# A change to a kernel

A Trainium2 kernel in raw Bass. Each change is traced through the code before it is run; then its result is given, and at the end why.

## The inputs

The reference program's inputs, by name, type and shape:

~~~text
L0_attn_x: float32 [2, 1024, 128]
L0_attn_in_proj_w: float32 [512, 128]
L0_attn_conv_w: float32 [256, 1, 4]
L0_attn_conv_b: float32 [256]
L0_attn_x_proj_w: float32 [96, 256]
L0_attn_dt_proj_w: float32 [256, 64]
L0_attn_dt_proj_b: float32 [256]
L0_attn_A_log: float32 [256, 16]
L0_attn_Dp: float32 [256]
L0_attn_out_proj_w: float32 [128, 256]
L0_ffn_weight: float32 [128, 128]
L0_ffn_bias: float32 [128]
L1_attn_A_log: float32 [16]
L1_attn_B: float32 [16, 128]
L1_attn_C: float32 [128, 16]
L1_attn_D: float32 [128]
L1_attn_W_delta: float32 [128, 128]
L1_attn_b_delta: float32 [128]
L1_ffn_Wr: float32 [128, 8]
L1_ffn_norm_w: float32 [8, 128]
L1_ffn_Wg: float32 [8, 128, 256]
L1_ffn_Wu: float32 [8, 128, 256]
L1_ffn_Wd: float32 [8, 256, 128]
L1_ffn_f_norm: float32 [128]
L1_ffn_fWg: float32 [128, 64]
L1_ffn_fWu: float32 [128, 64]
L1_ffn_fWd: float32 [64, 128]
~~~

## The kernel

This version passes the check below. Parts that the changes do not touch are left out, as marked.

~~~python
from contextlib import ExitStack
import concourse.bass as bass
from concourse import mybir
F32 = mybir.dt.float32
F32R = mybir.dt.float32r
F16 = mybir.dt.float16
BF16 = mybir.dt.bfloat16
F8 = mybir.dt.float8e4
U32 = mybir.dt.uint32
ALU = mybir.AluOpType
ACT = mybir.ActivationFunctionType
AX = mybir.AxisListType
P = 128
BATCH, LENGTH = 2, 1024
TOKENS = BATCH * LENGTH
CHUNK = 512
BLOCKS = CHUNK // P
CHUNKS = TOKENS // CHUNK
PER_BATCH = LENGTH // CHUNK
HALVES = 2
INNER = HALVES * P
STATE = 16
RANK = 64
TAPS = 4
EXPERTS = 8
HIDDEN = 256
SIDE = 64
CAPACITY = 512
LN_EPS = 1e-5
RMS_EPS = 1e-6
RING = 4
STEPS = CHUNKS * STATE
LEAD = 2
GROUP = 3
NETS = EXPERTS + 1
EXP_LN = "natural_log_exp_and_others"
PARAMS = {
    "ident": P, "conv_w": HALVES * TAPS, "conv_b": HALVES, "dt_b": HALVES, "a_log": HALVES * STATE,
    "skip": HALVES, "in_x": HALVES * P, "in_res": INNER, "x_proj": HALVES * 96, "dt_proj": INNER,
    "out_proj": HALVES * P, "ffn_w": P, "ffn_b": P, "l1_b": STATE, "l1_c": P, "l1_d": 1, "l1_delta": P,
    "l1_delta_b": 1, "l1_a_log": 1, "router": EXPERTS, "norm_w": EXPERTS, "f_norm": 1,
    "side_g": SIDE, "side_u": SIDE, "side_d": P, "before": P, "index": EXPERTS,
}
AT, _n = {}, 0
for _k, _w in PARAMS.items():
    AT[_k] = (_n, _w)
    _n += _w
PARAM_COLS = _n
FIRST_COLS = AT["out_proj"][0]
STEP = tuple(range(STATE))
_PRE = tuple(at - STATE for at in (1.5, 1.5, 2, 2, 3, 4, 4, 4))
_TAIL = tuple(at + STATE for at in (1, 2, 2.5, 2.6, 3.5, 4, 4.1, 5.5, 6, 6.5, 7, 7, 7.5, 7.6, 8, 8.5))
_GATE = tuple(STATE + at for at in (8, 10.5, 13) for e in range(GROUP))
_UP = tuple(STATE + at + e * 0.5 + 0.5 for at in (8, 10.5, 13) for e in range(GROUP))
def _later(places, by):
    return tuple(at + by for at in places)
PLACES = {
    "sync": {"pre": _PRE, "step": STEP, "fin": (33,)},
    "tensor": {"pre": _PRE, "skip": (1,), "finish": _later(STEP, 1.5), "tail": _TAIL, "gate": _GATE, "up": _UP,
               "down": _later(_UP, 1)},
    "scalar": {"pre": _PRE, "step": _later(STEP, -LEAD), "tail": _TAIL, "gate": _GATE, "fin": (32.5, 33)},
    "gpsimd": {"du": (-8,), "step": _later(STEP, -LEAD), "tail": _TAIL},
    "vector": {"delta": (-10.5,), "step": STEP, "finish": _later(STEP, 1.5), "tail": _TAIL, "join": _later(_UP, 0.5),
               "accum": _later(_UP, 1.5), "fin": (32.5, 33)},
}
class Marks:
    def __init__(self, sem, names):
        self.sem, self.names = sem, names.split()
        assert len(set(self.names)) == len(self.names)
    def done(self, c, name):
        return c * len(self.names) + self.names.index(name) + 1
def build(nc, x_t, params, w_gate, w_up, w_down, bc_dram, out):
    with ExitStack() as ctx:
        def sb(name, shape, dt=F32):
            return ctx.enter_context(nc.sbuf_tensor(name, shape, dt))
        def bank(name):
            return ctx.enter_context(nc.psum_tensor(name, [P, 512], F32))
        def sem(name):
            return ctx.enter_context(nc.semaphore(name))
        par = sb("par", [P, PARAM_COLS])
        def par_of(name):
            a, w = AT[name]
            return par[:, a:a + w]
        ident = par_of("ident")
        conv_w, conv_b, dt_b = par_of("conv_w"), par_of("conv_b"), par_of("dt_b")
        skip = par_of("skip")
        in_x = par_of("in_x").rearrange("p (h m) -> p h m", h=HALVES)
        in_res = par_of("in_res")
# ... lines 89 to 103 left out
        before = sb("before", [P, P], BF16)
# ... lines 105 to 110 left out
        sp_relu = sb("sp_relu", [P, HALVES, CHUNK])
        acc = sb("acc", [P, BLOCKS, P])
        x1 = sb("x1", [P, BLOCKS, P])
        hn = x1
        conv_diag = sp_relu[:, :, :].rearrange("p h (k d) -> p h k d", k=TAPS)
        ffn_t, ffn_t2, ffn_t3, ffn_big = (acc[:, i, :] for i in range(4))
        w_loaded = {"wg": gelu[:, 0:2, :, :].rearrange("p r f (e n) -> p (r f e) n", n=HIDDEN),
                    "wu": hidden[:, :, :, :].rearrange("p r f (e n) -> p (r f e) n", n=HIDDEN)}
        l1_ln = l1_abs = gelu[:, 0, 0, :]
        l1_exp = gelu[:, 0, 1, :]
        l1_relu = gelu[:, 1, 0, :]
        l1_sp = l1_t = gelu[:, 1, 1, :]
        l1_step, l1_decay = gelu[0:STATE, 2, 0, :], gelu[0:STATE, 2, 1, :]
        l1_drive = hidden[0:STATE, 1, 0, :]
        u = sb("u", [P, HALVES, CHUNK])
        res_gate = sb("res_gate", [P, 2, HALVES, CHUNK])
        low = sb("low", [RANK + 2 * STATE, 2, CHUNK])
        sp_abs = sb("sp_abs", [P, HALVES, CHUNK])
        sp_exp = sb("sp_exp", [P, HALVES, CHUNK])
        sp_ln = sp_abs
        delta = sb("delta", [P, 2, HALVES, CHUNK])
        du = sb("du", [P, 2, HALVES, CHUNK])
        b_row = sb("b_row", [P, 2, 2, CHUNK])
        c_row = sb("c_row", [P, 2, 2, CHUNK])
        decay = sb("decay", [P, RING, HALVES, CHUNK])
        drive = sb("drive", [P, RING, HALVES, CHUNK])
        state, product = drive, decay
        carry = sb("carry", [P, HALVES, STATE])
        stats = sb("stats", [P, BLOCKS, 6])
        moments = sb("moments", [P, BLOCKS, 2])
        var_log = sb("var_log", [P, BLOCKS])
        rstd = sb("rstd", [P, BLOCKS])
        shift = sb("shift", [P, BLOCKS])
        x1_bias = sb("x1_bias", [P, BLOCKS, P])
        x1_q = sb("x1_q", [P, CHUNK], F8)
        ffn_out = sb("ffn_out", [P, BLOCKS, P], F16)
        r2 = x2 = x1_bias
        x2_t = sb("x2_t", [P, CHUNK])
        l1_state = sb("l1_state", [STATE, 2, CHUNK])
        mean_sq = sb("mean_sq", [P, BLOCKS])
        rms = sb("rms", [P, BLOCKS])
        rms_inv = sb("rms_inv", [P, BLOCKS])
        scale3 = sb("scale3", [P, BLOCKS])
# ... lines 154 to 186 left out
        ps_pre = bank("ps_pre")
        ps_y = [bank("ps_y0"), bank("ps_y1")]
        ps_g = [bank("ps_g0"), bank("ps_g1")]
        ps_u = [bank("ps_u0"), bank("ps_u1")]
# ... lines 191 to 196 left out
        loaded_down = sem("loaded_down")
        stored = sem("stored")
        pool_const = sem("pool_const")
        setup_dve = Marks(sem("setup_dve"), "diag zero skip_diag rate ones clip small_a clip_half half_a "
                          "big small mask diff mix cast before l1_diag side_g side_u")
        setup_act = Marks(sem("setup_act"), "a_exp l1_exp conv0 conv1")
        setup_pe = Marks(sem("setup_pe"), "conv0 conv1")
        split_dve = sem("split_dve")
        pre_pe = Marks(sem("pre_pe"), "conv0 conv1 res0 res1 low dt0 dt1")
        skip_pe = sem("skip_pe")
        pre_act = Marks(sem("pre_act"), "u0 u1 gate0 gate1 low abs0 relu0 abs1 relu1 exp0 exp1 ln0 ln1")
        pre_dve = Marks(sem("pre_dve"), "t0 a0 b0 t1 a1 b1 delta0 delta1")
        du_pool = sem("du_pool")
        rows_out = sem("rows_out")
        b_in = [sem(f"b_in{i}") for i in range(2)]
        c_in = [sem(f"c_in{i}") for i in range(2)]
        decay_act = sem("decay_act")
        drive_pool = sem("drive_pool")
        state_dve = sem("state_dve")
        carry_dve = sem("carry_dve")
        product_dve = sem("product_dve")
        y_pe = sem("y_pe")
        tail_pe = Marks(sem("tail_pe"), "r1 x1t ffn x2t dlt bx mean r3 hnt logits counts")
        tail_act = Marks(sem("tail_act"), "l1 rstd1 x1 x1q ffn l2 rstd2 x2 x2t abs exp ln relu step decay "
                         "l3 rstd3 l4 rms hn hnt hi x3 exps acc")
        tail_dve = Marks(sem("tail_dve"), "yg0 yg1 st1 mo1 sh1 r2 st2 mo2 sh2 t a b sp drive scan st3 mo3 vr msq sh3 inv s3 "
                         "f3 lo lg top cen tot tinv probs sort where wf p1 p2 picked late over kept w0 w wsum xw red psum pbef")
        tail_pool = Marks(sem("tail_pool"), "bias")
        gate_pe = sem("gate_pe")
        gelu_act = sem("gelu_act")
        up_pe = sem("up_pe")
        hidden_dve = sem("hidden_dve")
        down_pe = sem("down_pe")
        acc_dve = sem("acc_dve")
        fin_act = Marks(sem("fin_act"), "l rstd result")
        fin_dve = Marks(sem("fin_dve"), "st mo sh")
        def after(eng, marks, c, name):
            eng.wait_ge(marks.sem, marks.done(c, name))
        def tokens(c):
            return c // PER_BATCH, c % PER_BATCH * CHUNK
        def block_of(ap, j):
            return ap[:, j * P:(j + 1) * P]
        def blocks_of(ap):
            return ap.rearrange("p (j d) -> p j d", j=BLOCKS)
        def run(engine, **parts):
            order = sorted((STATE * c + at, c, i, k) for i, kind in enumerate(parts) for c in range(CHUNKS)
                           for k, at in enumerate(PLACES[engine][kind]))
            kinds = list(parts.values())
            for _, c, i, k in order:
                kinds[i](c, k)
        block = ctx.enter_context(nc.Block())
        @block.sync
        def _(sp):
            sp.dma_start(par[:, 0:FIRST_COLS], params[:, 0:FIRST_COLS]).then_inc(loaded_first, 16)
            for c in range(CHUNKS):
                b, t0 = tokens(c)
                sp.dma_start(x_in[:, b, TAPS - 1 + t0:TAPS - 1 + t0 + CHUNK],
                             x_t[:, c * CHUNK:(c + 1) * CHUNK]).then_inc(loaded_x[c], 16)
                if c == 0:
                    sp.dma_start(par[:, FIRST_COLS:], params[:, FIRST_COLS:]).then_inc(loaded_rest, 16)
            sp.dma_start(w_loaded["wg"], w_gate).then_inc(loaded_gate, 16)
            sp.dma_start(w_loaded["wu"], w_up).then_inc(loaded_up, 16)
            sp.dma_start(wd[:], w_down).then_inc(loaded_down, 16)
            def pair(m, ring, arrived, row, used):
                c, n = divmod(2 * m, STATE)
                if m >= 2:
                    sp.wait_ge(used, 2 * (m - 2) + 2)
                if n == 0:
                    sp.wait_ge(rows_out, 16 * (c + 1))
                sp.dma_start(ring[:, m % 2, :, :],
                             bc_dram[c % 2, None, row + n:row + n + 2, :].broadcast_to([P, 2, CHUNK])).then_inc(arrived[m % 2], 16)
            def pre(c, k):
                if k == 4:
                    after(sp, pre_act, c, "low")
                    if c >= 2:
                        for i in range(2):
                            sp.wait_ge(b_in[i], 16 * STATE // 4 * (c - 1))
                            sp.wait_ge(c_in[i], 16 * STATE // 4 * (c - 1))
                    sp.dma_start(bc_dram[c % 2], low[RANK:RANK + 2 * STATE, c % 2, :]).then_inc(rows_out, 16)
            def step(c, n):
                g = c * STATE + n
                if g == 0:
                    pair(0, b_row, b_in, 0, drive_pool)
                    pair(0, c_row, c_in, STATE, product_dve)
                    pair(1, b_row, b_in, 0, drive_pool)
                if g % 2 == 0:
                    if g + 2 < STEPS:
                        pair(g // 2 + 1, c_row, c_in, STATE, product_dve)
                    if g + 4 < STEPS:
                        pair(g // 2 + 2, b_row, b_in, 0, drive_pool)
            def fin(c, k):
                after(sp, fin_act, c, "result")
                sp.dma_start(out[c * CHUNK:(c + 1) * CHUNK, :].rearrange("(j t) d -> t j d", j=BLOCKS),
                             result[:, :, :]).then_inc(stored, 16)
            run("sync", pre=pre, step=step, fin=fin)
            sp.wait_ge(stored, 16 * CHUNKS)
        @block.tensor
        def _(pe):
            mm, turn = nc.tensor.matmul, nc.tensor.transpose
            def setup():
                after(pe, setup_dve, 0, "diag")
                for h in range(HALVES):
                    for k in range(TAPS):
                        last = mm(block_of(ps_y[h][:, :], k), in_x[:, h, :], conv_diag[:, h, k, :], start=True, stop=True)
                    last.then_inc(setup_pe.sem, 1)
            def pre(c, k):
                q = c % 2
                b, t0 = tokens(c)
                if k < 2:
                    if k == 1:
                        after(pe, pre_act, c, "u0")
                    elif c:
                        after(pe, pre_act, c - 1, "relu1")
                    else:
                        after(pe, setup_act, 0, "conv1")
                        after(pe, setup_dve, 0, "zero")
                    pe.wait_ge(loaded_x[c], 16)
                    for tap in range(TAPS):
                        last = mm(ps_pre[:, :], conv_proj[:, k, tap, :], x_in[:, b, t0 + tap:t0 + tap + CHUNK],
                                  start=(tap == 0), stop=(tap == TAPS - 1))
                elif k < 4:
                    after(pe, pre_act, c, ("u1", "gate0")[k - 2])
                    last = mm(ps_pre[:, :], block_of(in_res, k - 2), x_in[:, b, TAPS - 1 + t0:TAPS - 1 + t0 + CHUNK],
                              start=True, stop=True)
                elif k == 4:
                    after(pe, pre_act, c, "gate1")
                    for h in range(HALVES):
                        last = mm(ps_pre[0:RANK + 2 * STATE, :], x_proj[:, h, :], u[:, h, :],
                                  start=(h == 0), stop=(h == 1))
                elif k < 7:
                    h = k - 5
                    after(pe, pre_act, c, ("low", "relu0")[h])
                    last = mm(ps_pre[:, :], dt_proj[0:RANK, h * P:(h + 1) * P], low[0:RANK, q, :], start=True, stop=True)
                if k < 7:
                    last.then_inc(pre_pe.sem, 1)
            def skip_in(c, k):
                if c == 0:
                    after(pe, setup_dve, 0, "skip_diag")
                    after(pe, pre_act, 0, "u1")
                else:
                    after(pe, tail_dve, c - 1, "yg1")
                for h in range(HALVES):
                    last = mm(ps_y[h][:, :], skip_diag[:, h, :], u[:, h, :], start=True, stop=False)
                last.then_inc(skip_pe, 1)
            def finish(c, n):
                g = c * STATE + n
                pe.wait_ge(product_dve, g + 1)
                for h in range(HALVES):
                    last = mm(ps_y[h][:, :], ident, product[:, g % RING, h, :], start=False, stop=(n == STATE - 1))
                last.then_inc(y_pe, 1)
            def tail(c, k):
                q = c % 2
                b, t0 = tokens(c)
                if k == 0:
                    after(pe, tail_dve, c, "yg1")
                    if c:
                        pe.wait_ge(hidden_dve, 2 * NETS * c)
                        pe.wait_ge(gelu_act, 2 * NETS * c)
                    for j in range(BLOCKS):
                        t = TAPS - 1 + t0 + j * P
                        mm(block_of(ps_u[1][:, :], j), x_in[:, b, t:t + P], ident, start=True, stop=False)
                        for h in range(HALVES):
                            last = mm(block_of(ps_u[1][:, :], j), res_gate[:, q, h, j * P:(j + 1) * P], out_proj[:, h, :],
                                      start=False, stop=(h == 1))
                    last.then_inc(tail_pe.sem, 1)
                if k == 2:
                    after(pe, tail_act, c, "x1")
                    for j in range(BLOCKS):
                        last = turn(block_of(ps_g[1][:, :], j), x1[:, j, :], ident)
                    last.then_inc(tail_pe.sem, 1)
                if k == 3:
                    after(pe, tail_act, c, "x1q")
                    for j in range(BLOCKS):
                        last = mm(block_of(ps_u[0][:, :], j), x1_q[:, j * P:(j + 1) * P], ffn_q[:, :], start=True, stop=True)
                    last.then_inc(tail_pe.sem, 1)
                if k == 5:
                    after(pe, tail_act, c, "x2")
                    for j in range(BLOCKS):
                        last = turn(block_of(ps_g[0][:, :], j), x2[:, j, :], ident)
                    last.then_inc(tail_pe.sem, 1)
                if k == 6:
                    after(pe, tail_act, c, "x2t")
                    mm(ps_u[0][:, :], par_of("l1_delta"), x2_t[:, :], start=True, stop=True).then_inc(tail_pe.sem, 1)
                    mm(ps_u[1][0:STATE, :], par_of("l1_b"), x2_t[:, :], start=True, stop=True).then_inc(tail_pe.sem, 1)
                if k == 7:
                    after(pe, tail_dve, c, "sp")
                    mm(ps_g[1][0:STATE, :], mean_w[:, :], l1_sp[:, :], start=True, stop=True).then_inc(tail_pe.sem, 1)
                if k == 8:
                    after(pe, tail_dve, c, "scan")
                    for j in range(BLOCKS):
                        mm(block_of(ps_g[0][:, :], j), x2_t[:, j * P:(j + 1) * P], l1_diag[:, :], start=True, stop=False)
                        last = mm(block_of(ps_g[0][:, :], j), l1_state[:, q, j * P:(j + 1) * P],
                                  par_of("l1_c")[0:STATE, :], start=False, stop=True)
                    last.then_inc(tail_pe.sem, 1)
                if k == 11:
                    after(pe, tail_act, c, "hn")
                    for j in range(BLOCKS):
                        last = turn(block_of(ps_u[0][:, :], j), hn[:, j, :], ident)
                    last.then_inc(tail_pe.sem, 1)
                if k == 12:
                    after(pe, tail_act, c, "hnt")
                    for j in range(BLOCKS):
                        last = mm(ps_g[1][:, j * EXPERTS:(j + 1) * EXPERTS], hn_t[:, j * P:(j + 1) * P],
                                  par_of("router"), start=True, stop=True)
                    last.then_inc(tail_pe.sem, 1)
                if k == 14:
# ... lines 403 to 405 left out
                    for j in range(BLOCKS):
                        o = ps_acc[:, j * EXPERTS:(j + 1) * EXPERTS]
                        mm(o, before[:, :], picked[:, j, :], start=True, stop=False)
                        for i in range(j):
                            mm(o, ones[:, :], picked[:, i, :], start=False, stop=False)
                        last = mm(o, ones[:, :], picked_before[:, :], start=False, stop=True)
                    last.then_inc(tail_pe.sem, 1)
            def layer_in(banks, kind, e, f):
                for i, (wp, hp) in enumerate(((0, 0), (0, 1), (1, 0))):
                    last = mm(banks[f][:, :], w_in[kind][wp][:, e, f * P:(f + 1) * P], hn_parts[hp][:, :],
                              start=(i == 0), stop=(i == 2))
                return last
            def gate(c, e):
                m = NETS * c + e
                if e == 0:
# ... lines 421 to 426 left out
                if e == EXPERTS:
                    pe.wait_ge(gelu_act, 2 * m)
                    mm(ps_g[0][0:SIDE, :], side_g[:, :], hn_t[:, :], start=True, stop=True).then_inc(gate_pe, 2)
                    return
                for f in range(2):
                    if e:
                        pe.wait_ge(gelu_act, 2 * (m - 1) + f + 1)
                    layer_in(ps_g, "wg", e, f).then_inc(gate_pe, 1)
            def up(c, e):
                m = NETS * c + e
                if e == EXPERTS:
                    pe.wait_ge(hidden_dve, 2 * m)
                    mm(ps_u[0][0:SIDE, :], side_u[:, :], hn_t[:, :], start=True, stop=True).then_inc(up_pe, 2)
                    return
                for f in range(2):
                    if e:
                        pe.wait_ge(hidden_dve, 2 * (m - 1) + f + 1)
                    layer_in(ps_u, "wu", e, f).then_inc(up_pe, 1)
            def down(c, e):
                m = NETS * c + e
                pe.wait_ge(hidden_dve, 2 * m + 2)
                if e:
                    pe.wait_ge(acc_dve, m)
                else:
                    after(pe, tail_dve, c, "late")
                for j in range(BLOCKS):
                    for f in range(2 if e < EXPERTS else 1):
                        if e < EXPERTS:
                            last = mm(block_of(ps_acc[:, :], j), hidden[:, m % 2, f, j * P:(j + 1) * P], wd[:, e, f, :],
                                      start=(f == 0), stop=(f == 1))
                        else:
                            last = mm(block_of(ps_acc[:, :], j), hidden[0:SIDE, m % 2, 0, j * P:(j + 1) * P],
                                      par_of("side_d")[0:SIDE, :], start=True, stop=True)
                last.then_inc(down_pe, 1)
            setup()
            run("tensor", pre=pre, skip=skip_in, finish=finish, tail=tail, gate=gate, up=up, down=down)
        @block.scalar
        def _(act):
            def do(marks, out_, in_, func, **kw):
                nc.scalar.activation(out_, in_, func, **kw).then_inc(marks.sem, 1)
            def copy(marks, out_, in_, **kw):
                nc.scalar.copy(out_, in_, **kw).then_inc(marks.sem, 1)
            def setup():
                act.wait_ge(loaded_first, 16)
                act.wait_ge(pool_const, 3)
                do(setup_act, decay_rate[:, :, :], par_of("a_log").rearrange("p (h n) -> p h n", h=HALVES), ACT.Exp)
                act.wait_ge(loaded_rest, 16)
                do(setup_act, l1_rate[:, :], par_of("l1_a_log")[0:STATE, :], ACT.Exp)
                for h in range(HALVES):
                    after(act, setup_pe, 0, f"conv{h}")
                    copy(setup_act, conv_proj[:, h, :, :], ps_y[h][:, :].rearrange("p (k d) -> p k d", k=TAPS))
            def pre(c, k):
                q = c % 2
                if k < 2:
                    after(act, pre_pe, c, f"conv{k}")
                    if c and k == 0:
                        act.wait_ge(du_pool, c)
                        act.wait_ge(skip_pe, c)
                    do(pre_act, u[:, k, :], ps_pre[:, :], ACT.Silu, bias=conv_b[:, k:k + 1])
# ... lines 486 to 497 left out
                elif k < 7:
                    h = k - 5
                    after(act, pre_pe, c, f"dt{h}")
                    if c and h == 0:
                        after(act, pre_dve, c - 1, "delta1")
                    do(pre_act, sp_abs[:, h, :], ps_pre[:, :], ACT.Abs, bias=dt_b[:, h:h + 1])
                    do(pre_act, sp_relu[:, h, :], ps_pre[:, :], ACT.Relu, bias=dt_b[:, h:h + 1])
                else:
                    for h in range(HALVES):
                        after(act, pre_act, c, f"abs{h}")
                        do(pre_act, sp_exp[:, h, :], sp_abs[:, h, :], ACT.Exp, scale=-1.0)
                    for h in range(HALVES):
                        after(act, pre_act, c, f"exp{h}")
                        do(pre_act, sp_ln[:, h, :], sp_exp[:, h, :], ACT.Ln, bias=1.0)
            def step(c, n):
                g = c * STATE + n
                if n == 0:
                    after(act, pre_dve, c, "delta1")
                if g == 0:
                    after(act, setup_dve, 0, "rate")
                if g >= RING:
                    act.wait_ge(y_pe, g - RING + 1)
                for h in range(HALVES):
                    nc.scalar.activation(decay[:, g % RING, h, :], delta[:, c % 2, h, :], ACT.Exp,
                                         scale=decay_rate[:, h, n:n + 1]).then_inc(decay_act, 1)
            def rsqrt(marks, c, log, log_name, in_, eps_, out_):
                do(marks, log, in_, ACT.Ln, bias=eps_)
                after(act, marks, c, log_name)
                do(marks, out_, log, ACT.Exp, scale=-0.5)
            def normalise(marks, out_, of, scales, shifts):
                for j in range(BLOCKS):
                    last = nc.scalar.activation(out_[:, j, :], of(j), ACT.Identity,
                                                bias=shifts[:, j:j + 1], scale=scales[:, j:j + 1])
                last.then_inc(marks.sem, 1)
            def tail(c, k):
                if k == 1:
                    after(act, tail_dve, c, "mo1")
                    rsqrt(tail_act, c, var_log[:, :], "l1", moments[:, :, 1], eps[:, 0:1], rstd[:, :])
                if k == 2:
                    after(act, tail_dve, c, "sh1")
                    normalise(tail_act, x1, lambda j: block_of(ps_u[1][:, :], j), rstd, shift)
                if k == 3:
                    after(act, tail_pe, c, "x1t")
                    copy(tail_act, x1_q[:, :], ps_g[1][:, :], saturate=False)
                if k == 4:
                    after(act, tail_pe, c, "ffn")
                    copy(tail_act, ffn_out[:, :, :], blocks_of(ps_u[0][:, :]))
                    after(act, tail_dve, c, "mo2")
                    rsqrt(tail_act, c, var_log[:, :], "l2", moments[:, :, 1], eps[:, 0:1], rstd[:, :])
                if k == 5:
                    after(act, tail_dve, c, "sh2")
                    normalise(tail_act, x2, lambda j: r2[:, j, :], rstd, shift)
                if k == 6:
                    after(act, tail_pe, c, "x2t")
                    copy(tail_act, x2_t[:, :], ps_g[0][:, :])
                if k == 7:
                    after(act, tail_pe, c, "dlt")
                    do(tail_act, l1_abs, ps_u[0][:, :], ACT.Abs, bias=par_of("l1_delta_b"))
                    after(act, tail_act, c, "abs")
                    do(tail_act, l1_exp, l1_abs, ACT.Exp, scale=-1.0)
                    after(act, tail_act, c, "exp")
                    do(tail_act, l1_ln, l1_exp, ACT.Ln, bias=1.0)
                    do(tail_act, l1_relu, ps_u[0][:, :], ACT.Relu, bias=par_of("l1_delta_b"))
                if k == 8:
                    after(act, tail_pe, c, "mean")
                    copy(tail_act, l1_step, ps_g[1][0:STATE, :])
                    do(tail_act, l1_decay, ps_g[1][0:STATE, :], ACT.Exp, scale=l1_rate[:, :])
                if k == 9:
                    after(act, tail_dve, c, "mo3")
                    rsqrt(tail_act, c, var_log[:, :], "l3", moments[:, :, 1], eps[:, 0:1], rstd[:, :])
                if k == 10:
                    after(act, tail_dve, c, "msq")
                    rsqrt(tail_act, c, var_log[:, :], "l4", mean_sq[:, :], eps[:, 1:2], rms[:, :])
                if k == 11:
                    after(act, tail_dve, c, "f3")
                    normalise(tail_act, hn, lambda j: block_of(ps_g[0][:, :], j), scale3, shift3)
                if k == 12:
                    after(act, tail_pe, c, "hnt")
                    copy(tail_act, hn_t[:, :], ps_u[0][:, :])
                    copy(tail_act, hn_parts[0][:, :], ps_u[0][:, :])
                    normalise(tail_act, x3, lambda j: block_of(ps_g[0][:, :], j), rstd, shift)
                if k == 13:
                    after(act, tail_dve, c, "cen")
                    do(tail_act, exps[:, :, :], centred[:, :, :], ACT.Exp)
                if k == 15:
                    after(act, tail_dve, c, "xw")
                    if c:
                        after(act, fin_act, c - 1, "result")
                    for j in range(BLOCKS):
                        last = nc.scalar.mul(acc[:, j, :], x3[:, j, :], x_weight[:, j:j + 1])
                    last.then_inc(tail_act.sem, 1)
            def gate(c, e):
                m = NETS * c + e
                rows = P if e < EXPERTS else SIDE
                for f in range(2 if e < EXPERTS else 1):
                    inc = 1 if e < EXPERTS else 2
                    act.wait_ge(gate_pe, 2 * m + f + inc)
                    if m >= GROUP:
                        act.wait_ge(hidden_dve, 2 * (m - GROUP) + 2)
                    nc.scalar.activation(gelu[0:rows, m % GROUP, f, :], ps_g[f][0:rows, :], ACT.Gelu).then_inc(gelu_act, inc)
                if e % GROUP == GROUP - 1:
                    nc.scalar.preload_act_table_set(EXP_LN)
            def fin(c, k):
                if k == 0:
                    after(act, fin_dve, c, "mo")
                    rsqrt(fin_act, c, var_log4[:, :], "l", moments4[:, :, 1], eps[:, 0:1], rstd4[:, :])
                if k == 1:
                    after(act, fin_dve, c, "sh")
                    if c:
                        act.wait_ge(stored, 16 * c)
                    normalise(fin_act, result, lambda j: acc[:, j, :], rstd4, shift4)
            setup()
            run("scalar", pre=pre, step=step, tail=tail, gate=gate, fin=fin)
        @block.gpsimd
        def _(pool):
            nc.gpsimd.memset(eps[:, 0:1], LN_EPS).then_inc(pool_const, 1)
            nc.gpsimd.memset(mean_w[:, :], 1.0 / P).then_inc(pool_const, 1)
            nc.gpsimd.memset(eps[:, 1:2], RMS_EPS).then_inc(pool_const, 1)
            def make_du(c, k):
                after(pool, pre_dve, c, "delta1")
                if c >= 2:
                    pool.wait_ge(drive_pool, STATE * (c - 1))
                nc.gpsimd.tensor_tensor(du[:, c % 2, :, :], delta[:, c % 2, :, :], u[:, :, :], ALU.mult).then_inc(du_pool, 1)
            def step(c, n):
                g = c * STATE + n
                if n == 0:
                    pool.wait_ge(du_pool, c + 1)
                pool.wait_ge(b_in[g // 2 % 2], 16 * (g // 4 + 1))
                if g >= RING:
                    pool.wait_ge(product_dve, g - RING + 1)
                    cc, nn = divmod(g - RING, STATE)
                    if cc % PER_BATCH == 0:
                        pool.wait_ge(carry_dve, (cc // PER_BATCH) * STATE + nn + 1)
                nc.gpsimd.tensor_tensor(drive[:, g % RING, :, :], du[:, c % 2, :, :],
                                        b_row[:, g // 2 % 2, n % 2:n % 2 + 1, :].broadcast_to([P, HALVES, CHUNK]),
                                        ALU.mult).then_inc(drive_pool, 1)
            def tail(c, k):
                if k == 2:
                    after(pool, tail_act, c, "x1")
                    nc.gpsimd.tensor_tensor(x1_bias[:, :, :], x1[:, :, :],
                                            par_of("ffn_b")[:, None, :].broadcast_to([P, BLOCKS, P]),
                                            ALU.add).then_inc(tail_pool.sem, 1)
            run("gpsimd", du=make_du, step=step, tail=tail)
        @block.vector
        def _(dve):
            v = nc.vector
            def do(marks, ins):
                ins.then_inc(marks.sem, 1)
            def own(marks, c, name):
                dve.wait_ge(marks.sem, marks.done(c, name))
            def setup():
                dve.wait_ge(loaded_first, 16)
                for h in range(HALVES):
                    for k in range(TAPS):
                        i = h * TAPS + k
                        last = v.tensor_scalar(conv_diag[:, h, k, :], ident, conv_w[:, i:i + 1], None, ALU.mult)
                do(setup_dve, last)
                do(setup_dve, v.memset(x_in[:, :, 0:TAPS - 1], 0.0))
                for h in range(HALVES):
                    last = v.tensor_scalar(skip_diag[:, h, :], ident, skip[:, h:h + 1], None, ALU.mult)
                do(setup_dve, last)
                dve.wait_ge(loaded_rest, 16)
                after(dve, setup_act, 0, "l1_exp")
                v.tensor_scalar(l1_rate[:, :], l1_rate[:, :], -1.0, None, ALU.mult)
# ... lines 662 to 665 left out
                own(setup_dve, 0, "clip")
                do(setup_dve, v.tensor_copy(ffn_small[:, :], ffn_t[:, :], saturate=False))
                do(setup_dve, v.tensor_scalar(ffn_t2[:, :], w, 448.0, -448.0, ALU.min, ALU.max))
                own(setup_dve, 0, "clip_half")
                do(setup_dve, v.tensor_scalar(ffn_half[:, :], ffn_t2[:, :], 0.5, None, ALU.mult, saturate=False))
                own(setup_dve, 0, "half_a")
                do(setup_dve, v.tensor_scalar(ffn_big[:, :], ffn_half[:, :], 2.0, None, ALU.mult))
# ... lines 673 to 678 left out
                own(setup_dve, 0, "mix")
                do(setup_dve, v.tensor_tensor(ffn_q[:, :], ffn_t3[:, :], ffn_t[:, :], ALU.add))
                do(setup_dve, v.tensor_copy(before[:, :], par_of("before")))
                do(setup_dve, v.scalar_tensor_tensor(l1_diag[:, :], ident, par_of("l1_d"), ident, ALU.mult, ALU.add))
                do(setup_dve, v.tensor_scalar(side_g[:, :], par_of("side_g"), par_of("f_norm"), None, ALU.mult))
                do(setup_dve, v.tensor_scalar(side_u[:, :], par_of("side_u"), par_of("f_norm"), None, ALU.mult))
                v.memset(picked_before[:, :], 0.0)
                v.memset(picked_sum[:, :], 0.0)
            def split(e):
                norm = par_of("norm_w")[:, e:e + 1]
                for i, (kind, loaded) in enumerate((("wg", loaded_gate), ("wu", loaded_up))):
                    dve.wait_ge(loaded, 16)
                    high, low_part = (x[:, e, :] for x in w_in[kind])
                    v.tensor_scalar(high, w_loaded[kind][:, e, :], norm, None, ALU.mult).then_inc(split_dve, 1)
                    dve.wait_ge(split_dve, 4 * e + 2 * i + 1)
                    v.scalar_tensor_tensor(low_part, w_loaded[kind][:, e, :], norm, high, ALU.mult,
                                           ALU.subtract).then_inc(split_dve, 1)
            def make_delta(c, k):
# ... lines 697 to 700 left out
                for h in range(HALVES):
                    do(pre_dve, v.tensor_scalar(delta[:, q, h, :], sp_exp[:, h, :], 1.0, -1.0, ALU.add, ALU.add))
                    own(pre_dve, c, f"t{h}")
                    do(pre_dve, v.tensor_tensor(delta[:, q, h, :], sp_ln[:, h, :], delta[:, q, h, :], ALU.subtract))
                    own(pre_dve, c, f"a{h}")
                    do(pre_dve, v.tensor_tensor(delta[:, q, h, :], delta[:, q, h, :], sp_exp[:, h, :], ALU.add))
                for h in range(HALVES):
                    own(pre_dve, c, f"b{h}")
                    do(pre_dve, v.tensor_tensor(delta[:, q, h, :], delta[:, q, h, :], sp_relu[:, h, :], ALU.add))
            def step(c, n):
                g = c * STATE + n
                first = c % PER_BATCH == 0
                dve.wait_ge(drive_pool, g + 1)
                if not first:
                    dve.wait_ge(carry_dve, (c // PER_BATCH) * STATE + n + 1)
                for h in range(HALVES):
                    dve.wait_ge(decay_act, 2 * g + h + 1)
                    v.tensor_tensor_scan(state[:, g % RING, h, :], decay[:, g % RING, h, :], drive[:, g % RING, h, :],
                                         0.0 if first else carry[:, h, n:n + 1], ALU.mult, ALU.add).then_inc(state_dve, 1)
            def finish(c, n):
                g = c * STATE + n
                if c == 0 and n % 2 == 0:
                    split(n // 2)
                dve.wait_ge(state_dve, 2 * g + 2)
                dve.wait_ge(c_in[g // 2 % 2], 16 * (g // 4 + 1))
                v.tensor_tensor(product[:, g % RING, :, :], state[:, g % RING, :, :],
                                c_row[:, g // 2 % 2, n % 2:n % 2 + 1, :].broadcast_to([P, HALVES, CHUNK]),
                                ALU.mult).then_inc(product_dve, 1)
                if c % PER_BATCH == 0:
                    v.tensor_copy(carry[:, :, n:n + 1], state[:, g % RING, :, CHUNK - 1:CHUNK]).then_inc(carry_dve, 1)
            def layer_norm_stats(marks, c, of, st, mo):
                for j in range(BLOCKS):
                    last = v.bn_stats(stats[:, j, :], of(j))
                do(marks, last)
                own(marks, c, st)
                for j in range(BLOCKS):
                    last = v.bn_aggr(moments[:, j, :], stats[:, j, :])
                do(marks, last)
            def layer_norm_shift(marks, act_marks, c, r, means, scales, shifts):
                after(dve, act_marks, c, r)
                do(marks, v.scalar_tensor_tensor(shifts[:, :], means, -1.0, scales[:, :], ALU.mult, ALU.mult))
            def each(ap):
                return ap[:, :, None].broadcast_to([P, BLOCKS, EXPERTS])
            def tail(c, k):
                q = c % 2
                if k == 0:
                    dve.wait_ge(y_pe, STATE * (c + 1))
                    for h in range(HALVES):
                        do(tail_dve, v.tensor_tensor(res_gate[:, q, h, :], res_gate[:, q, h, :], ps_y[h][:, :], ALU.mult))
                if k == 1:
                    after(dve, tail_pe, c, "r1")
                    layer_norm_stats(tail_dve, c, lambda j: block_of(ps_u[1][:, :], j), "st1", "mo1")
                if k == 2:
                    layer_norm_shift(tail_dve, tail_act, c, "rstd1", moments[:, :, 0], rstd, shift)
                if k == 4:
                    after(dve, tail_act, c, "ffn")
                    after(dve, tail_pool, c, "bias")
                    do(tail_dve, v.tensor_tensor(r2[:, :, :], ffn_out[:, :, :], x1_bias[:, :, :], ALU.add))
                    own(tail_dve, c, "r2")
                    layer_norm_stats(tail_dve, c, lambda j: r2[:, j, :], "st2", "mo2")
                if k == 5:
                    layer_norm_shift(tail_dve, tail_act, c, "rstd2", moments[:, :, 0], rstd, shift)
                if k == 7:
                    after(dve, tail_act, c, "relu")
                    do(tail_dve, v.tensor_scalar(l1_t[:, :], l1_exp[:, :], 1.0, -1.0, ALU.add, ALU.add))
                    own(tail_dve, c, "t")
                    do(tail_dve, v.tensor_tensor(l1_t[:, :], l1_ln[:, :], l1_t[:, :], ALU.subtract))
                    own(tail_dve, c, "a")
                    do(tail_dve, v.tensor_tensor(l1_t[:, :], l1_t[:, :], l1_exp[:, :], ALU.add))
                    own(tail_dve, c, "b")
                    do(tail_dve, v.tensor_tensor(l1_sp[:, :], l1_t[:, :], l1_relu[:, :], ALU.add))
                if k == 8:
                    after(dve, tail_act, c, "decay")
                    do(tail_dve, v.tensor_tensor(l1_drive[:, :], l1_step[:, :], ps_u[1][0:STATE, :], ALU.mult))
                    own(tail_dve, c, "drive")
                    first = c % PER_BATCH == 0
                    do(tail_dve, v.tensor_tensor_scan(l1_state[:, q, :], l1_decay[:, :], l1_drive[:, :],
                                                      0.0 if first else l1_state[:, 1 - q, CHUNK - 1:CHUNK],
                                                      ALU.mult, ALU.add))
                if k == 9:
                    after(dve, tail_pe, c, "r3")
# ... lines 782 to 788 left out
                if k == 11:
                    after(dve, tail_act, c, "rms")
                    own(tail_dve, c, "sh3")
                    do(tail_dve, v.scalar_tensor_tensor(rms_inv[:, :], mean_sq[:, :], RMS_EPS, rms[:, :], ALU.add, ALU.mult))
                    do(tail_dve, v.tensor_tensor(scale3[:, :], rstd[:, :], rms[:, :], ALU.mult))
                    do(tail_dve, v.tensor_tensor(shift3[:, :], shift[:, :], rms[:, :], ALU.mult))
# ... lines 795 to 805 left out
                if k == 14:
                    after(dve, tail_act, c, "exps")
                    do(tail_dve, v.tensor_reduce(total[:, :], exps[:, :, :], AX.X, ALU.add))
                    own(tail_dve, c, "tot")
                    do(tail_dve, v.reciprocal(total_inv[:, :], total[:, :]))
# ... lines 811 to 827 left out
                    own(tail_dve, c, "p2")
                    do(tail_dve, v.tensor_tensor(picked[:, :, :], pick1[:, :, :], pick2[:, :, :], ALU.add))
                if k == 15:
                    after(dve, tail_pe, c, "counts")
# ... lines 832 to 837 left out
                    own(tail_dve, c, "over")
                    do(tail_dve, v.tensor_scalar(kept[:, :], overflow, -1.0, 1.0, ALU.mult, ALU.add))
                    do(tail_dve, v.tensor_tensor(weight0[:, :, :], probs[:, :, :], picked[:, :, :], ALU.mult))
                    own(tail_dve, c, "w0")
                    do(tail_dve, v.tensor_tensor(weight, weight0[:, :, :], each(kept), ALU.mult))
                    own(tail_dve, c, "w")
                    do(tail_dve, v.tensor_reduce(weight_sum[:, :], weight, AX.X, ALU.add))
                    own(tail_dve, c, "wsum")
                    do(tail_dve, v.tensor_scalar(x_weight[:, :], weight_sum[:, :], 2.0, None, ALU.add))
# ... lines 847 to 851 left out
            def join(c, e):
                m = NETS * c + e
                rows = P if e < EXPERTS else SIDE
                inc = 1 if e < EXPERTS else 2
                if m >= 2:
                    dve.wait_ge(down_pe, m - 1)
                for f in range(2 if e < EXPERTS else 1):
                    dve.wait_ge(gelu_act, 2 * m + f + inc)
                    dve.wait_ge(up_pe, 2 * m + f + inc)
                    v.tensor_tensor(hidden[0:rows, m % 2, f, :], gelu[0:rows, m % GROUP, f, :], ps_u[f][0:rows, :],
                                    ALU.mult).then_inc(hidden_dve, inc)
            def accum(c, e):
                m = NETS * c + e
                dve.wait_ge(down_pe, m + 1)
                if e:
                    dve.wait_ge(acc_dve, m)
                else:
                    after(dve, tail_act, c, "acc")
                for j in range(BLOCKS):
                    last = v.scalar_tensor_tensor(acc[:, j, :], block_of(ps_acc[:, :], j), net_weight[:, j, e:e + 1],
                                                  acc[:, j, :], ALU.mult, ALU.add)
                last.then_inc(acc_dve, 1)
            def fin(c, k):
                if k == 0:
                    dve.wait_ge(acc_dve, NETS * (c + 1))
                    for j in range(BLOCKS):
                        last = v.bn_stats(stats4[:, j, :], acc[:, j, :])
                    do(fin_dve, last)
                    own(fin_dve, c, "st")
                    for j in range(BLOCKS):
                        last = v.bn_aggr(moments4[:, j, :], stats4[:, j, :])
                    do(fin_dve, last)
                if k == 1:
                    layer_norm_shift(fin_dve, fin_act, c, "rstd", moments4[:, :, 0], rstd4, shift4)
            setup()
            run("vector", delta=make_delta, step=step, finish=finish, tail=tail, join=join, accum=accum, fin=fin)
def kernel(**inputs):
# ... lines 889 to 892 left out
    def halves(w):
        return w.reshape(HALVES, P, -1).transpose(1, 0, 2).reshape(P, -1)
    def padded(w):
        return np.concatenate([w, np.zeros((P - w.shape[0], w.shape[1]), w.dtype)])
# ... lines 897 to 935 left out
    ins = [nc.dram_tensor(k, w.shape, F32, kind="ExternalInput").ap() for k, w in arrays.items()]
    ins.append(nc.dram_tensor("bc_dram", (2, 2 * STATE, CHUNK), F32, kind="Internal").ap())
    out = nc.dram_tensor("out", (TOKENS, P), F32, kind="ExternalOutput").ap()
# ... lines 939 to 942 left out
~~~

## The check

Each version is built for the chip and then run in the instruction-level simulator with its race detector on. The run must end, and the outputs must be finite and agree with the reference within bounds. A version can fail by a data race, a semaphore race, a deadlock, NaN or inf, wrong values, a read of memory that it has not written, or a refusal by the build. The simulator fills memory that was never written with NaN and refuses most reads of bytes that still belong to an earlier tile. The race detector takes semaphore waits and drains, with what follows from them, as order. Queue order serves between TensorE's matmuls and transposes, except in the row-tile case below; on another engine it does not order a compute instruction's write after an earlier compute instruction's read, whatever the distance. It also counts as data races, when nothing orders them, two engines on one PSUM bank and 32-partition quadrant, reads included; two matmuls from different row tiles of one tiling mode into one bank and quadrant; and two Pool instructions in which different Q7 cores both read or both write the same 16 partitions, the cores being counted from each operand's start partition. A wait on an engine's compute instruction covers its earlier compute instructions. Most reads of SBUF or PSUM bytes last written under another tensor's name are refused, padding included.

## Change 1, to the kernel above

~~~diff
--- before.py
+++ after.py
@@ -48,18 +48,18 @@
 PARAM_COLS = _n
 FIRST_COLS = AT["out_proj"][0]
 STEP = tuple(range(STATE))
-_PRE = tuple(at - STATE for at in (1.5, 1.5, 2, 2, 3, 4, 4, 4))
-_TAIL = tuple(at + STATE for at in (1, 2, 2.5, 2.6, 3.5, 4, 4.1, 5.5, 6, 6.5, 7, 7, 7.5, 7.6, 8, 8.5))
+_PRE = tuple(at - STATE for at in (1.7, 1.7, 2, 2, 3, 4, 4, 4))
+_TAIL = tuple(at + STATE for at in (1.5, 2, 2.5, 2.6, 3.5, 4, 4.1, 5.5, 6, 6.5, 7, 7, 7.5, 7.6, 8, 8.5))
 _GATE = tuple(STATE + at for at in (8, 10.5, 13) for e in range(GROUP))
 _UP = tuple(STATE + at + e * 0.5 + 0.5 for at in (8, 10.5, 13) for e in range(GROUP))
 def _later(places, by):
     return tuple(at + by for at in places)
 PLACES = {
     "sync": {"pre": _PRE, "step": STEP, "fin": (33,)},
-    "tensor": {"pre": _PRE, "skip": (1,), "finish": _later(STEP, 1.5), "tail": _TAIL, "gate": _GATE, "up": _UP,
+    "tensor": {"pre": _PRE, "skip": (1.6,), "finish": _later(STEP[1::2], 2.5), "tail": _TAIL, "gate": _GATE, "up": _UP,
                "down": _later(_UP, 1)},
     "scalar": {"pre": _PRE, "step": _later(STEP, -LEAD), "tail": _TAIL, "gate": _GATE, "fin": (32.5, 33)},
-    "gpsimd": {"du": (-8,), "step": _later(STEP, -LEAD), "tail": _TAIL},
+    "gpsimd": {"du": (-8,), "step": _later(STEP, -LEAD), "pair": _later(STEP[1::2], 1.6), "tail": _TAIL},
     "vector": {"delta": (-10.5,), "step": STEP, "finish": _later(STEP, 1.5), "tail": _TAIL, "join": _later(_UP, 0.5),
                "accum": _later(_UP, 1.5), "fin": (32.5, 33)},
 }
@@ -215,6 +215,7 @@
         state_dve = sem("state_dve")
         carry_dve = sem("carry_dve")
         product_dve = sem("product_dve")
+        pair_pool = sem("pair_pool")
         y_pe = sem("y_pe")
         tail_pe = Marks(sem("tail_pe"), "r1 x1t ffn x2t dlt bx mean r3 hnt logits counts")
         tail_act = Marks(sem("tail_act"), "l1 rstd1 x1 x1q ffn l2 rstd2 x2 x2t abs exp ln relu step decay "
@@ -339,10 +340,10 @@
                     last = mm(ps_y[h][:, :], skip_diag[:, h, :], u[:, h, :], start=True, stop=False)
                 last.then_inc(skip_pe, 1)
             def finish(c, n):
-                g = c * STATE + n
-                pe.wait_ge(product_dve, g + 1)
+                g = c * STATE + 2 * n + 1
+                pe.wait_ge(pair_pool, g // 2 + 1)
                 for h in range(HALVES):
-                    last = mm(ps_y[h][:, :], ident, product[:, g % RING, h, :], start=False, stop=(n == STATE - 1))
+                    last = mm(ps_y[h][:, :], ident, product[:, g % RING, h, :], start=False, stop=(g % STATE == STATE - 1))
                 last.then_inc(y_pe, 1)
             def tail(c, k):
                 q = c % 2
@@ -516,7 +517,7 @@
                 if g == 0:
                     after(act, setup_dve, 0, "rate")
                 if g >= RING:
-                    act.wait_ge(y_pe, g - RING + 1)
+                    act.wait_ge(pair_pool if g % 2 == 0 else y_pe, (g - RING) // 2 + 1)
                 for h in range(HALVES):
                     nc.scalar.activation(decay[:, g % RING, h, :], delta[:, c % 2, h, :], ACT.Exp,
                                          scale=decay_rate[:, h, n:n + 1]).then_inc(decay_act, 1)
@@ -631,13 +632,18 @@
                 nc.gpsimd.tensor_tensor(drive[:, g % RING, :, :], du[:, c % 2, :, :],
                                         b_row[:, g // 2 % 2, n % 2:n % 2 + 1, :].broadcast_to([P, HALVES, CHUNK]),
                                         ALU.mult).then_inc(drive_pool, 1)
+            def pair_up(c, n):
+                g = c * STATE + 2 * n + 1
+                pool.wait_ge(product_dve, g + 1)
+                nc.gpsimd.tensor_tensor(product[:, g % RING, :, :], product[:, g % RING, :, :],
+                                        product[:, (g - 1) % RING, :, :], ALU.add).then_inc(pair_pool, 1)
             def tail(c, k):
                 if k == 2:
                     after(pool, tail_act, c, "x1")
                     nc.gpsimd.tensor_tensor(x1_bias[:, :, :], x1[:, :, :],
                                             par_of("ffn_b")[:, None, :].broadcast_to([P, BLOCKS, P]),
                                             ALU.add).then_inc(tail_pool.sem, 1)
-            run("gpsimd", du=make_du, step=step, tail=tail)
+            run("gpsimd", du=make_du, step=step, pair=pair_up, tail=tail)
         @block.vector
         def _(dve):
             v = nc.vector
@@ -744,7 +750,7 @@
             def tail(c, k):
                 q = c % 2
                 if k == 0:
-                    dve.wait_ge(y_pe, STATE * (c + 1))
+                    dve.wait_ge(y_pe, STATE // 2 * (c + 1))
                     for h in range(HALVES):
                         do(tail_dve, v.tensor_tensor(res_gate[:, q, h, :], res_gate[:, q, h, :], ps_y[h][:, :], ALU.mult))
                 if k == 1:
~~~

### Trace

1. Hunks, in order.
 - Places: the first two `_PRE` entries go 1.5 to 1.7; `_TAIL[0]` goes 1 to 1.5; tensor `skip` goes 1 to 1.6; tensor `finish` becomes eight entries per chunk at n+2.5 for odd n; gpsimd gains `pair` at n+1.6 for odd n.
 - New semaphore `pair_pool`.
 - PE `finish` waits `pair_pool`, multiplies only odd ring slots, and increments `y_pe` once per pair.
 - ACT `step` waits `pair_pool` for even g and `y_pe` for odd g before rewriting a `decay` slot.
 - Pool gains `pair_up`, an in-place add on `product` (which is `decay`), and its `run` call gains `pair=pair_up`.
 - DVE `tail` k=0 waits `STATE // 2 * (c + 1)`.

2. Indices of `finish`. `g = c * STATE + 2 * n + 1` with n from 0 to 7 gives g = 1, 3, ..., 15 for c=0 and 49, ..., 63 for c=3. `pe.wait_ge(pair_pool, g // 2 + 1)` gives 1, 2, ..., 8 and 25, ..., 32. `stop=(g % STATE == STATE - 1)` is true at g = 15, 31, 47, 63, the last of each chunk. The total `y_pe` per chunk is 8, which matches the DVE wait of 8, 16, 24, 32. The counts close.

3. Are the sums complete? `pair_up` adds slot (g-1)%4 into slot g%4: g=1 adds slot 0 into 1, g=3 adds 2 into 3, g=63 adds 2 into 3. Both products are written by DVE before `pool.wait_ge(product_dve, g + 1)` passes. PE reads slots 1 and 3 alone, after the pair. Every n enters once, and the operands are F32 in SBUF, which GpSimd may reach. Each Q7 core reads and writes its own 16 partitions, so the in-place add crosses no cores.

4. Can ACT overwrite a slot too early? For g=4, slot 0, the wait is `pair_pool` >= 1, so pair (0,1) has read slot 0. For g=5, slot 1, the wait is `y_pe` >= (5-4)//2+1 = 1, so PE has read slot 1. For g=63 the wait is `y_pe` >= 30, which is the finish of g=59, since 59//2+1 = 30. The scan and product accesses precede these by the chain of waits. No data race here.

5. Does the Pool `drive` write still hold? `pool.wait_ge(product_dve, g - RING + 1)` and the `carry_dve` wait are untouched, and PE reads `product`, not `drive`. It closes.

6. PSUM at the chunk border. PE items near place 17.5 for c=0: `finish(0,7)` at 15+2.5 = 17.5 and `tail(0,0)` at 16+1.5 = 17.5. The sort key falls to kind order, where `finish` precedes `tail`. Then `skip_in(1)` at 17.6 waits `yg1` of chunk 0. So `ps_y` is read by DVE before the next `start=True`. `pre(2,0)` at 17.7 follows the skip. This is closed by `after(pe, tail_dve, c - 1, "yg1")`.

7. Does the new wait order let every queue advance? In chunk 0 there is no tail work. ACT `step(0,4)` at place 2 waits `pair_pool` >= 1, from Pool place 2.6; that pair waits `product_dve` >= 2, DVE `finish(0,1)` at place 2.5, whose scan inputs are decay and drive of g=0 and 1, issued earlier. Pool entries before 2.6 are `step` at places up to 2 and none of them waits on ACT. It advances.

8. The same point in chunk 1, where tail(0) runs. ACT `step(1,4)`: g=20, place 16+4-2 = 18. Its wait is `act.wait_ge(pair_pool ...)` with (20-4)//2+1 = 9. Chunk 0 supplies 8 increments, so the ninth comes from `pair_up(1,0)`, g=17, at Pool place 16+1+1.6 = 18.6.

9. What stands in front of that on Pool? `tail` uses `_TAIL`, with `_TAIL[2]` = 18.5 for c=0. Its k=2 body is `after(pool, tail_act, c, "x1")` then the `x1_bias` add. 18.5 sorts before 18.6, so Pool meets this wait before `pair_up(1,0)`.

10. Who gives `x1`? Mark 3 of `tail_act` comes only from ACT `tail(0,2)`, `normalise(tail_act, x1, ...)`, at ACT place 18.5. ACT `step(1,4)` is at 18, so it stands earlier on the ACT queue. ACT tail(0,1) at place 18 supplies only `l1` and `rstd1`, marks 1 and 2. `tail_act` therefore stays at 2 while ACT is held.

11. The ring is shut. ACT at 18 needs `pair_pool` 9; Pool cannot issue that pair until `x1`; `x1` lies behind ACT's own wait. The Trainium skill describes each engine as having its own instruction stream, with ScalarE and GpSimd queues strict FIFO, so neither passes its wait. Before the change the ACT wait was `y_pe` >= 17, from PE `finish(1,0)` at 17.5, which did not depend on Pool's tail entry.

12. Remaining places. ACT at odd places p waits PE at p+0.5: for p=19, PE entries up to 19.5 wait on ACT entries at 18.6 or earlier, such as `x1q`, and on `gate1` of pre at 18. No second cycle is seen there. For even p=22, DVE `tail` k=8 waits ACT `decay` at 22, which sorts first by lower c. The left-out lines in `pre` and `tail` do not bear on steps 8 to 11.

13. Weighing. The sums, counts and slot reuse hold as far as followed, so no wrong value or race is expected earlier. The ACT and Pool cycle at chunk 1, n=4, is fixed by queue order and met on every schedule. The forecast is that the run stops there with engines waiting on each other.

Verdict before the run: it deadlocks (chance of passing: 3 in 100).

### Result

The version deadlocked.

~~~text
DeadlockException: Deadlock detected!
simulate(): machine quiescent with 44 timeline(s) still parked — deadlock:
  core 0 I-114: parked on SemWait { wait: SyncWait { sync_type: semaphore, id: 117, ant_name: Some("pre_act"), wait_mode: sem_ge_imm, wait_value: Some(31), wait_reg: None }, receive_overhead_ns: 0 }
  core 0 I-1709: parked on SemWait { wait: SyncWait { sync_type: semaphore, id: 130, ant_name: Some("pair_pool"), wait_mode: sem_ge_imm, wait_value: Some(9), wait_reg: None }, receive_overhead_ns: 8 }
  core 0 I-2491: parked on SemWait { wait: SyncWait { sync_type: semaphore, id: 133, ant_name: Some("tail_act"), wait_mode: sem_ge_imm, wait_value: Some(3), wait_reg: None }, receive_overhead_ns: 35 }
  core 0 I-3024: parked on SemWait { wait: SyncWait { sync_type: semaphore, id: 133, ant_name: Some("tail_act"), wait_mode: sem_ge_imm, wait_value: Some(5), wait_reg: None }, receive_overhead_ns: 11 }
  core 0 I-335: parked on SemWait { wait: SyncWait { sync_type: semaphore, id: 117, ant_name: Some("pre_act"), wait_mode: sem_ge_imm, wait_value: Some(29), wait_reg: None }, receive_overhead_ns: 29 }
[cut]
~~~

## Trying a fix

Steps 8 to 11 found this. I-1709 is ACT `step(1,4)` waiting for `pair_pool` 9; I-2491, waiting for `tail_act` 3, fits Pool `tail(0,2)`, queued at 18.5 before `pair_up(1,0)` at 18.6. Step 12 missed the same slip on PE: ACT `step(1,7)` at 21 needs `finish(1,1)` at 21.5, behind `tail(0,7)`, whose `sp` needs ACT at 21.5; `step(1,9)` at 23 likewise meets `hnt` at 23.5.

~~~diff
--- before.py
+++ after.py
@@ -57,8 +57,8 @@
 PLACES = {
     "sync": {"pre": _PRE, "step": STEP, "fin": (33,)},
-    "tensor": {"pre": _PRE, "skip": (1.6,), "finish": _later(STEP[1::2], 2.5), "tail": _TAIL, "gate": _GATE, "up": _UP,
+    "tensor": {"pre": _PRE, "skip": (1.6,), "finish": _later(STEP[1::2], 2.4), "tail": _TAIL, "gate": _GATE, "up": _UP,
                "down": _later(_UP, 1)},
     "scalar": {"pre": _PRE, "step": _later(STEP, -LEAD), "tail": _TAIL, "gate": _GATE, "fin": (32.5, 33)},
-    "gpsimd": {"du": (-8,), "step": _later(STEP, -LEAD), "pair": _later(STEP[1::2], 1.6), "tail": _TAIL},
+    "gpsimd": {"du": (-8,), "step": _later(STEP, -LEAD), "pair": _later(STEP[1::2], 1.4), "tail": _TAIL},
     "vector": {"delta": (-10.5,), "step": STEP, "finish": _later(STEP, 1.5), "tail": _TAIL, "join": _later(_UP, 0.5),
                "accum": _later(_UP, 1.5), "fin": (32.5, 33)},
~~~

`pair_up(1,0)` moves to 18.4, before the Pool tail, and needs only DVE up to 18.5, whose `rstd1` ACT gives before `step(1,4)`. PE `finish` moves to 21.4 and 23.4, before the tails at 21.5 and 23.5; the last finish, 17.4, still precedes `yg` and `skip`. Counts and slot waits stay unchanged. The remaining risk is a wait in a left-out line, likely the k=9 statistics at 22.5, or an overlooked cycle. Chance of passing: 87 in 100.

The patched version passed the check.

The pass confirms that placing `pair` at 1.4 and `finish` at 2.4 lets every queue finish; it was not run on a chip. The patch cures the fault: it changes queue order, adds no wait and keeps the pairing. It gives up the earlier turn of the Pool and PE tail entries, which now follow the pair work. The forecast guessed at left-out k=9 lines, and the pass shows no block there. The PE hunk was not tested alone.

## Why change 1 failed

The rule is that a wait closes a cycle when its release stands, on an in-order queue, behind an entry that needs the waiter's own later work. It comes from the code's `run` order and the Trainium skill's big-picture page, by which each engine has one instruction stream. Before the change ACT at place p waited for a PE `finish` at p-0.5, ahead of these tail entries. A chip would hang too (not run).

The trace in hindsight. Steps 8 to 11 decided it and hold. Step 7's list of Pool entries before 2.6 leaves out `du` of chunk 0 at -8, which waits for DVE `delta1` and was placed well before any ring wait. Step 12 tested odd place 19 and stopped short: at 21 and 23 the code shows further cycles, between ACT and PE, which the first stop hid; they were never run alone. The patched version moves both releases ahead of the tail entries. Its pass also bears out the sums, counts and slot reuse of steps 2 to 6, which the failing run could not test beyond its stop.

To carry over. When a slot's release moves to another in-order queue or later in it, list every wait sorted ahead of the releasing instruction, for each step of a chunk that overlaps other work, and see whether any needs the waiting engine's later entries, directly or through other engines.
